# Doubling the share of last-tile gathers in the second GNN layer that are served on chip by one-hot matmuls: group spacing, far-row load timing and offset table

A Trainium2 kernel in raw Bass, reviewed for correctness before it was run.

## The reference

~~~python
import numpy as np
import jax
import jax.numpy as jnp
def _softmax(x, axis=-1):
    return jax.nn.softmax(x, axis=axis)
def _gelu(x):
    return jax.nn.gelu(x, approximate=True)
def _silu(x):
    return jax.nn.silu(x)
def _sigmoid(x):
    return jax.nn.sigmoid(x)
def _layernorm(x, axis=-1, eps=1e-05):
    m = jnp.mean(x, axis=axis, keepdims=True)
    v = jnp.var(x, axis=axis, keepdims=True)
    return (x - m) / jnp.sqrt(v + eps)
def _scatter_add(tgt, idx, src, axis=0):
    return tgt.at[idx].add(src)
def _segment_sum(src, seg, n):
    return jax.ops.segment_sum(src, seg, n)
kernel_name = 'mk_gnn_resnorm_d2_gnn_r8_81a827'
def setup_inputs(seed: int=0):
    np.random.seed(seed)
    _w = jnp.asarray
    def _rec_inputs():
        import jax
        import jax.numpy as jnp
        _gk = jax.random.key(seed)
        x = -0.000202 + 1 * jax.random.normal(jax.random.fold_in(_gk, 1), (6250, 128), jnp.float32)
        src = jax.random.randint(jax.random.fold_in(_gk, 2), (100000,), 0, 6250, jnp.int32)
        dst = jax.random.randint(jax.random.fold_in(_gk, 3), (100000,), 0, 6250, jnp.int32)
        _o = jnp.argsort(dst, stable=True)
        src = src[_o]
        dst = dst[_o]
        edge_attr_128 = -8.62073e-06 + 0.999901 * jax.random.normal(jax.random.fold_in(_gk, 12), (100000, 128), jnp.float32)
        edge_type_100 = jax.random.randint(jax.random.fold_in(_gk, 14), (100000,), 0, 100, jnp.int32)
        return (x, src, dst, edge_attr_128, edge_type_100)
    x, src, dst, edge_attr_128, edge_type_100 = _rec_inputs()
    def _L0_gnn_setup():
        import jax, jax.numpy as jnp
        import numpy as np
        N_NODES, N_EDGES = (6250, 31250)
        IN_FEAT, OUT_FEAT, NUM_RELS, NUM_HEADS = (128, 128, 100, 4)
        key = jax.random.key(seed)
        ks = jax.random.split(key, 7)
        h = jax.random.normal(ks[0], (N_NODES, OUT_FEAT), dtype=jnp.float32)
        e = jax.random.normal(ks[1], (N_EDGES, IN_FEAT), dtype=jnp.float32)
        fc_w = jax.random.normal(ks[2], (NUM_HEADS * OUT_FEAT, IN_FEAT), dtype=jnp.float32) * 0.05
        attn = jax.random.normal(ks[3], (NUM_RELS, NUM_HEADS, OUT_FEAT), dtype=jnp.float32) * 0.05
        rel = jax.random.randint(ks[4], (N_EDGES,), 0, NUM_RELS, dtype=jnp.int64)
        src = jax.random.randint(ks[5], (N_EDGES,), 0, N_NODES, dtype=jnp.int64)
        dst = jax.random.randint(ks[6], (N_EDGES,), 0, N_NODES, dtype=jnp.int64)
        return {'h': h, 'e': e, 'fc_w': fc_w, 'attn': attn, 'rel': rel, 'src': src, 'dst': dst}
    _L0_gnn_all = _L0_gnn_setup()
    _L0_gnn_in = {k: v for k, v in _L0_gnn_all.items() if k in ('fc_w', 'attn')}
    del _L0_gnn_all
    def _L1_gnn_setup():
        import jax, jax.numpy as jnp
        import numpy as np
        N_NODES = 6250
        N_EDGES = 200000
        D = 128
        NEG_SLOPE = 0.01
        key = jax.random.key(seed)
        ks = jax.random.split(key, 8)
        features = jax.random.normal(ks[0], (N_NODES, D), dtype=jnp.float32)
        edge_index = jax.random.randint(ks[1], (2, N_EDGES), 0, N_NODES, dtype=jnp.int64)
        W = jax.random.normal(ks[2], (D, D), dtype=jnp.float32) * (1.0 / np.sqrt(D))
        b = jax.random.normal(ks[3], (D,), dtype=jnp.float32) * 0.01
        a1_w = jax.random.normal(ks[4], (D,), dtype=jnp.float32) * (1.0 / np.sqrt(D))
        a1_b = jax.random.normal(ks[5], (1,), dtype=jnp.float32) * 0.01
        a2_w = jax.random.normal(ks[6], (D,), dtype=jnp.float32) * (1.0 / np.sqrt(D))
        a2_b = jax.random.normal(ks[7], (1,), dtype=jnp.float32) * 0.01
        return {'features': features, 'edge_index': edge_index, 'W': W, 'b': b, 'a1_w': a1_w, 'a1_b': a1_b, 'a2_w': a2_w, 'a2_b': a2_b}
    _L1_gnn_all = _L1_gnn_setup()
    _L1_gnn_in = {k: v for k, v in _L1_gnn_all.items() if k in ('W', 'b', 'a1_w', 'a1_b', 'a2_w', 'a2_b')}
    del _L1_gnn_all
    return {'x': x, 'src': src, 'dst': dst, 'edge_attr_128': edge_attr_128, 'edge_type_100': edge_type_100, 'L0_gnn_fc_w': _L0_gnn_in['fc_w'], 'L0_gnn_attn': _L0_gnn_in['attn'], 'L1_gnn_W': _L1_gnn_in['W'], 'L1_gnn_b': _L1_gnn_in['b'], 'L1_gnn_a1_w': _L1_gnn_in['a1_w'], 'L1_gnn_a1_b': _L1_gnn_in['a1_b'], 'L1_gnn_a2_w': _L1_gnn_in['a2_w'], 'L1_gnn_a2_b': _L1_gnn_in['a2_b']}
def reference(x, src, dst, edge_attr_128, edge_type_100, L0_gnn_fc_w, L0_gnn_attn, L1_gnn_W, L1_gnn_b, L1_gnn_a1_w, L1_gnn_a1_b, L1_gnn_a2_w, L1_gnn_a2_b):
    import jax
    import jax.numpy as jnp
    def _L0_gnn_ref(h, e, fc_w, attn, rel, src, dst):
        import jax, jax.numpy as jnp
        import numpy as np
        N_NODES, N_EDGES = (6250, 31250)
        IN_FEAT, OUT_FEAT, NUM_RELS, NUM_HEADS = (128, 128, 100, 4)
        num_heads, out_feat = (attn.shape[1], attn.shape[2])
        f = (e @ fc_w.T).reshape(-1, num_heads, out_feat)
        w = attn[rel]
        feat = jnp.sum(jax.nn.leaky_relu(w * f, negative_slope=0.2), axis=1)
        msg = h[src] + feat
        return jax.ops.segment_sum(msg, dst, num_segments=h.shape[0])
    def _L1_gnn_ref(features, edge_index, W, b, a1_w, a1_b, a2_w, a2_b):
        import jax, jax.numpy as jnp
        import numpy as np
        N_NODES = 6250
        N_EDGES = 200000
        D = 128
        NEG_SLOPE = 0.01
        n = features.shape[0]
        h = features @ W.T + b
        s1 = h @ a1_w + a1_b[0]
        s2 = h @ a2_w + a2_b[0]
        src = edge_index[0]
        dst = edge_index[1]
        e = s1[src] + s2[dst]
        e = jnp.where(e >= 0, e, NEG_SLOPE * e)
        m = jax.ops.segment_max(e, src, num_segments=n)
        ex = jnp.exp(e - m[src])
        denom = jax.ops.segment_sum(ex, src, num_segments=n)
        att = ex / denom[src]
        out = jax.ops.segment_sum(att[:, None] * h[dst], src, num_segments=n)
        return out
    edge_index = jnp.stack([src, dst])
    x = _layernorm(x + _L0_gnn_ref(x, edge_attr_128, L0_gnn_fc_w, L0_gnn_attn, edge_type_100, src, dst), axis=-1)
    x = _layernorm(x + _L1_gnn_ref(x, edge_index, L1_gnn_W, L1_gnn_b, L1_gnn_a1_w, L1_gnn_a1_b, L1_gnn_a2_w, L1_gnn_a2_b), axis=-1)
    return x
_drawn_inputs = setup_inputs
def setup_inputs(seed=0):
    import zlib
    import numpy as np
    out = dict(_drawn_inputs(seed))
    spreads = {}
    factors = {'L1_gnn_b': 5.977}
    for name, (base, spread) in spreads.items():
        noise = np.random.default_rng([zlib.crc32(name.encode()), seed]).standard_normal(out[name].shape)
        drawn = base * np.exp(spread * noise) if base else spread * noise
        out[name] = jnp.asarray(drawn.astype(out[name].dtype))
    for name, factor in factors.items():
        out[name] = (out[name] * factor).astype(out[name].dtype)
    return out
~~~

## The kernel before

This version passed the check below.

Parts that the change does not touch are left out, as marked.

~~~python
from contextlib import ExitStack
import concourse.bass as bass
from concourse import mybir
ALU = mybir.AluOpType
ACT = mybir.ActivationFunctionType
AX = mybir.AxisListType
F32 = mybir.dt.float32
BF16 = mybir.dt.bfloat16
I32 = mybir.dt.int32
U16 = mybir.dt.uint16
F16 = mybir.dt.float16
F32R = mybir.dt.float32r
P = 128
N = 6250
E = 100000
NP = P * -(-N // P)
BN = 122
BMUL, BSHIFT = 2149, 18
NS = -(-N // BN)
NX = NS * BN
NLAST = N - (NS - 1) * BN
PMAIN = 112
CHUNKS = [(q, min(q + 8, NS)) for q in range(0, NS, 8)]
RUNS = [(0, 32), (32, 44), (44, NS)]
EARLY = RUNS[1][1]
TAIL = 48
BY_DVE = [q for q in range(NS) if (q % 4 == 3 if q < RUNS[0][1] else q % 2 == 1)]
BY_ACT = [q for q in range(NS) if q not in BY_DVE]
HC = 4
HCHUNKS = NS // HC
TG = 4
X_DVE = 3
GE = TG * P
G0 = 4 * -(-E // (4 * GE))
EP = G0 * GE
T0 = G0 * TG
HALF = T0 // 2
G1 = 8 * -(-(G0 + NS) // 8)
G1_LEAST = 8 * -(-G0 // 8)
T1 = G1 * TG
W = 64
NREL, NH = 100, 4
D4 = NH * P
SLOTS = 4
S1 = 8
LAG = 5
AHEAD = 5
I1_FIRST = G1_LEAST - 2 * 8 + AHEAD
D1 = 4
HROW = P + 2
HX = P + 3
OROW = P + 1
BIG = 1.0e30
SLOPE0, SLOPE1, EPS = 0.2, 0.01, 1e-5
J = 32
PARTS3 = 3
RSLOTS = 4
RLAG = 3
CH = -(-T1 // P)
NEAR_W = 5
NEAR_FIRST = 11
NEAR_PER = 4
NEAR_BACK = 0
NEAR_N = CH * P // (NEAR_PER * TG)
TS = CH * P * P
TRASH = 2 * TS
MAX_PASSES = max(-(-NP // W), GE // J)
PASS_IN = 16 * TG * G0 // SLOTS
PASS_SC = 16 * G0 // SLOTS
PAIR_BITS = 10
OH_ACT = list(range(5, NS, 6))
LOW_BITS = 12
def build(nc, x, x_t, e, src_pg, dst_pg, dst_g, rel_g, fcT, attn, WT, Wn, b, a1, a1b, a2, a2b, out):
    with ExitStack() as ctx:
        def sb(name, shape, dt=F32):
            return ctx.enter_context(nc.sbuf_tensor(name, shape, dt))
        def sem(name):
            return ctx.enter_context(nc.semaphore(name))
        def sems(name, n):
            return [sem(f"{name}{i}") for i in range(n)]
        base_dram = nc.dram_tensor("base_dram", (2, G0), I32).ap()
        table = nc.dram_tensor("sorted_edges", (TRASH + NS * J, 1), F32).ap()
        h_dram = nc.dram_tensor("h_rows", (NX + 1, HROW), F32).ap()
        h_blocks = h_dram[0:NX, :].rearrange("(b p) k -> p b k", p=BN)
        near_dram = nc.dram_tensor("near_records", (NEAR_N, P), I32).ap()
        near_row = near_dram.rearrange("m r -> (m r)")
        far_dram = nc.dram_tensor("far_rows", ((NEAR_N + 1) * P, HROW), F32).ap()
        loc_dram = nc.dram_tensor("sorted_sources", (TS // GE, GE), BF16).ap()
        iota_i = sb("iota_i", [P, 2 * P], I32)
        iota_row = sb("iota_row", [P, P])
        iota_ci = sb("iota_ci", [P, 1], I32)
        iota_col = sb("iota_col", [P, 1])
        neg_col = sb("neg_col", [P, 1])
        ident = sb("ident", [P, P])
        ident_b = sb("ident_b", [P, P], BF16)
        tri = sb("tri", [P, P])
        tri_b = sb("tri_b", [P, P], BF16)
        tri_high = sb("tri_high", [P, P], BF16)
        pair_col = sb("pair_col", [P, NS // 2], BF16)
        odd_b = sb("odd_b", [P, T0], BF16)
        neg_row = sb("neg_row", [P, NS])
        sel = sb("sel", [P, 2 * NS - 1], BF16)
        ones = sb("ones", [P, P])
        neg_big = sb("neg_big", [P, 1])
        eps_col = sb("eps_col", [P, 1])
        fc_sb = sb("fc_sb", [P, D4])
        at_p = sb("at_p", [NREL, 2, D4], F32R)
        w_out = sb("w_out", [P, P])
        wt_sb = sb("wt_sb", [P, HX])
# ... lines 110 to 162 left out
        msg = room[:, e_end:].rearrange("p (s u k) -> p s u k", s=2, u=TG)
        rel_sb = sb("rel_sb", [NREL, 2, GE], I32)
        rel_abs = sb("rel_abs", [NREL, GE])
        rel_oh = sb("rel_oh", [NREL, 2, GE], F32R)
        boh = sb("boh", [P, 2, TG, NS])
        joh = sb("joh", [P, 2, TG, J])
# ... lines 169 to 210 left out
        near_raw, near_dst = [w_flat[:, 2 * GE + j * P:2 * GE + (j + 1) * P].bitcast(I32) for j in (NEAR_W, NEAR_W + 1)]
        near_off, far_off = [rel_abs[:, j * NEAR_PER * NEAR_N:(j + 1) * NEAR_PER * NEAR_N].bitcast(I32) for j in range(2)]
        near_off_v, far_off_v = [f.rearrange("p (m c) -> p m c", c=NEAR_PER)[:, :, NEAR_PER - 1] for f in (near_off, far_off)]
        near_at = S1 * GE // 2 + SLOTS * GE
        near_bf, near_lo, near_in, near_b, far_idx = [
            accT[:, near_at + j * NEAR_N:near_at + (j + 1) * NEAR_N] for j in range(5)]
        spare = e_end + HROW
        near_pw, far_n = room[:, spare:spare + NEAR_W], room[:, spare + NEAR_W:spare + NEAR_W + 1]
        trips, far_col = [room[:, spare + NEAR_W + j:spare + NEAR_W + j + 1].bitcast(I32) for j in (1, 2)]
        near_b, far_idx = near_b.bitcast(I32), far_idx.bitcast(I32)
        neg_near = accT[:, near_at + 5 * NEAR_N:near_at + 13 * NEAR_N].rearrange("p (m w) -> p m w", w=8)
        near_gap = boh[:, :, :, :].rearrange("p s u k -> p (s u k)").bitcast(BF16)[:, 0:NEAR_W * P].rearrange(
            "p (w r) -> p w r", w=NEAR_W)
        loc_b = hs[:, :, :].rearrange("p a k -> p (a k)")[:, GE:GE + CH * P // 2].bitcast(BF16)
        loc_row = z[:, 1, :, :].rearrange("p a k -> p (a k)").bitcast(BF16).rearrange("p (s k) -> p s k", s=RSLOTS)
        at_f, at_r = z_flat[0:NREL, 0:D4], z_flat[0:NREL, D4:2 * D4]
        pos = [y_flat[:, 0:T0], z_flat[:, 0:T0]]
        hs_flat = hs[:, :, :].rearrange("p a k -> p (a k)")
# ... lines 229 to 234 left out
        both = z_flat[:, 0:CH * P].bitcast(I32)
        near_sd = sd.rearrange("p (m r) -> p m r", r=NEAR_PER * TG)[:, :, NEAR_PER * TG - 1]
        near_both = both.rearrange("p (m r) -> p m r", r=NEAR_PER * TG)[:, :, NEAR_PER * TG - 1]
        msg_flat = msg[:, :, :, :].rearrange("p s u k -> p (s u k)")
        blk_f, live = [msg_flat[:, j * G1:(j + 1) * G1] for j in range(2)]
# ... lines 240 to 254 left out
        FP = [ctx.enter_context(nc.psum_tensor(f"FP{i}", [P, 2, 512], F32)) for i in range(2)]
        WP = [ctx.enter_context(nc.psum_tensor(f"WP{i}", [P, 512], F32)) for i in range(2)]
# ... lines 257 to 261 left out
        EPS_T = ctx.enter_context(nc.psum_tensor("EP", [P, 512], F32))
        AP_ = ctx.enter_context(nc.psum_tensor("AP", [P, 512], F32))
# ... lines 264 to 268 left out
        def is_near(g):
            return g % NEAR_PER == NEAR_PER - 1 and g >= NEAR_FIRST
        def near_count(g):
            return g - (NEAR_FIRST - NEAR_PER)
        def sums_of(k):
            return (AP_[:, 0:OROW], FP[1][:, 1, 0:OROW])[k % 2]
# ... lines 275 to 408 left out
        NLOADS = 12
# ... lines 410 to 412 left out
        def group_count(eng):
            eng.wait_ge(s_count, 1)
            return eng.value_load(more_groups[0:1, 0:1], min_val=0, max_val=G1 - G1_LEAST)
        def landed(g, k):
            return 16 * TG + (g - k) * (6 if is_near(k + 2 * S1) else 8)
        def trip_count(eng):
            eng.wait_ge(s_trips, 1)
            return eng.value_load(trips[0:1, 0:1], min_val=1, max_val=NEAR_N)
        def meet(eng, p):
            eng.sem_inc(pass_end, 1)
# ... lines 423 to 426 left out
        def _(sp):
# ... lines 428 to 454 left out
            def group(g, k, lead):
# ... lines 456 to 461 left out
                sp.dma_start(rel_sb[:, k % 2, :],
                             rel_g[bass.ds(g, 1), :].to_broadcast([NREL, GE])).then_inc(rel_in[k % 2], 16)
            with sp.Fori(0, pass_count(sp)) as p:
                for k in range(SLOTS):
# ... lines 466 to 484 left out
            for c in range(HCHUNKS):
                sp.wait_ge(n_hb, HC * (c + 1))
                sp.dma_start(h_blocks[0:PMAIN, HC * c:HC * (c + 1), :],
                             h_sb[0:PMAIN, HC * c:HC * (c + 1), 0:HROW]).then_inc(h_out, 16)
                if c == HCHUNKS // 2:
                    sp.wait_ge(s_loc, 1)
                    sp.dma_start(loc_dram.rearrange("g (u r) -> (g u) r", r=P).rearrange("(c p) r -> p c r", p=P),
                                 loc_b.rearrange("p (c r) -> p c r", r=P)).then_inc(loc_out, 16)
                    sp.dma_start(near_dram.rearrange("(c a) r -> a c r", c=CH),
                                 loc_i[NEAR_PER * TG - 1:P:NEAR_PER * TG, :].rearrange("p (c r) -> p c r", r=P)).then_inc(near_out, 16)
            sp.wait_ge(loc_out, 16)
            sp.wait_ge(near_out, 16)
            for k in range(RSLOTS):
                sources(k, k, True)
            n_trips = trip_count(sp)
            sp.sem_inc(far_put, 16)
            with sp.Fori(0, n_trips) as j:
                sp.wait_ge(far_landed, j * 16 + 16)
                sp.dma_start(far_dram[bass.ds(j * P + P, P), :], far_got).then_inc(far_put, 16)
                sp.wait_ge(far_put, j * 16 + 32)
                sp.sem_inc(sp_turn, 1)
            def near_records(g):
                if not isinstance(g, int) or g > NEAR_FIRST:
                    sp.wait_ge(near_shifted, g - NEAR_FIRST)
                sp.dma_start(near_raw[0:BN, :],
                             near_row[bass.ds((g - (NEAR_PER - 1)) * (P // NEAR_PER), P)].rearrange("(o r) -> o r", o=1)
                             .to_broadcast([BN, P])).then_inc(near_loaded, 16)
            def far_row(g):
                r = sp.value_load(far_off[0:1, bass.ds(g, 1)], min_val=0, max_val=NEAR_N * P)
                if not isinstance(g, int) or g > NEAR_FIRST:
                    sp.wait_ge(near_added, g - NEAR_FIRST)
                sp.dma_start(far_rows, far_dram[bass.ds(r, P), :]).then_inc(far_loaded, 16)
            def near_loads(g, k, base):
                if is_near(base + k + 2):
                    near_records(g + 2)
                if is_near(base + k - NEAR_BACK):
                    far_row(g - NEAR_BACK)
            more = group_count(sp)
            for g in range(RSLOTS, G1_LEAST - S1):
                sources(g, g % S1, False)
                near_loads(g, g % S1, g - g % S1)
            with sp.Fori(G1_LEAST - S1, sp.snap(more + (G1_LEAST - S1 + 1)), S1) as i:
                for k in range(S1):
                    sources(i + k, k, False)
                    near_loads(i + k, k, G1_LEAST - S1)
            sp.wait_ge(h_out, 16 * HCHUNKS)
            sp.wait_ge(h_small, 16 * HCHUNKS)
            for q0, q1 in CHUNKS:
                full = min(q1, NS - 1)
                sp.wait_ge(fin_act, sum(q < q1 for q in BY_ACT))
                sp.wait_ge(fin_dve, sum(q < q1 for q in BY_DVE))
                sp.dma_start(out[q0 * BN:full * BN, :].rearrange("(b p) k -> p b k", p=BN)[0:PMAIN, :, :],
                             xn[0:PMAIN, q0:full, :]).then_inc(s_out, 16)
            sp.dma_start(out[(NS - 1) * BN:N, :], xn[0:NLAST, NS - 1, :]).then_inc(s_out, 16)
            sp.wait_ge(s_out, 16 * (len(CHUNKS) + 1))
        @block.gpsimd
        def _(pool):
            pool.iota(iota_i[:, :], pattern=[[1, 2 * P]], base=0, channel_multiplier=0).then_inc(s_iota, 1)
            pool.iota(iota_ci[:, :], pattern=[[0, 1]], base=0, channel_multiplier=1).then_inc(s_iota, 1)
            pool.memset(zero, 0.0).then_inc(s_clear, 1)
            pool.memset(one_row[:, :], 1.0).then_inc(s_clear, 1)
            pool.memset(off[:, :], 0.0).then_inc(s_clear, 1)
            pool.memset(pos[0], 0.0).then_inc(s_clear, 1)
            pool.memset(s1t[:, :], 0.0).then_inc(s_clear, 1)
            pool.wait_ge(s_const, 2)
            pool.memset(pos[1], 0.0).then_inc(s_clear, 1)
            pool.wait_ge(s_filled, 48)
            def group(g, k, lead):
                if not lead:
                    pool.wait_ge(agg_done, g - SLOTS + 1)
                    pool.sem_inc(pool_turn, 1)
                for u in range(TG):
                    pool.indirect_dma_start(xg[:, k, u, 0:P], None, x[:, :], bass.IndirectOffsetOnAxis(
                        ap=pk[:, g, u:u + 1], axis=0)).then_inc(xg_in[k], 16)
            def scatter(g, k, lead):
                pool.wait_ge(r_copied, g + 1)
                if k:
                    pool.wait_ge(sc_in[k - 1], PASS_SC * p + 16 + (g - k) * 4)
                elif not lead:
                    pool.wait_ge(sc_in[SLOTS - 1], PASS_SC * p + g * 4)
                pool.sem_inc(pool_turn, 1)
                pool.indirect_dma_start(table[:, :], bass.IndirectOffsetOnAxis(ap=spot_i[:, g:g + 1], axis=0),
                                        runs[:, k, :], None).then_inc(sc_in[k], 16)
            with pool.Fori(0, pass_count(pool)) as p:
                for k in range(SLOTS):
                    group(k, k, True)
                    if k >= RLAG:
                        scatter(k - RLAG, k - RLAG, True)
                for g in range(SLOTS, G0):
                    group(g, g % SLOTS, False)
                    scatter(g - RLAG, (g - RLAG) % SLOTS, False)
# ... lines 576 to 595 left out
            def late_group1(g, k):
# ... lines 597 to 599 left out
                for u in range(TG - is_near(k + 2 * S1)):
                    pool.indirect_dma_start(hg[k][:, u, :], None, h_dram[:, :], bass.IndirectOffsetOnAxis(
                        ap=idx1[:, k, u:u + 1], axis=0)).then_inc(g_in[k], 16)
            more = group_count(pool)
            for k in range(S1):
                group1(k, k, True)
# ... lines 606 to 612 left out
            for g in range(S1, I1_FIRST):
                group1(g, g % S1, False)
            for g in range(I1_FIRST, G1_LEAST - S1):
                late_group1(g, g % S1)
            with pool.Fori(G1_LEAST - S1, pool.snap(more + (G1_LEAST - S1 + 1)), S1) as i:
                for k in range(S1):
                    late_group1(i + k, k)
# ... lines 620 to 627 left out
        def _(act):
# ... lines 629 to 652 left out
            def relation(g, k, lead):
# ... lines 654 to 656 left out
                nc.scalar.activation(rel_abs[:, :], rel_sb[:, k % 2, :], ACT.Abs,
                                     bias=neg_col[0:NREL, :]).then_inc(rel_absd, 1)
                act.wait_ge(rel_absd, g + 1)
                if k >= 2 or not lead:
# ... lines 661 to 676 left out
            def window_gap(g, k, lead):
                if not (lead and k == 0):
                    act.wait_ge(doh_ready, g)
                for u in range(TG):
                    ins = nc.scalar.activation(win_gap[:, u, :], iota_row[:, 0:W], ACT.Abs,
                                               bias=dloc[:, g * TG + u:g * TG + u + 1], scale=-1.0)
                ins.then_inc(gap_made, 1)
# ... lines 684 to 762 left out
            def near_onehot(g, k):
                act.wait_ge(near_shifted, near_count(g))
                for w in range(NEAR_W):
                    ins = nc.scalar.activation(near_gap[0:BN, w, :], near_dst[0:BN, :], ACT.Abs,
                                               bias=neg_near[0:BN, :, :].rearrange("p m w -> p (m w)")[:, bass.ds((g - (NEAR_PER - 1)) * (8 // NEAR_PER) + w, 1)])
                ins.then_inc(near_gapped, NEAR_PER)
                act.wait_ge(near_gapped, near_count(g))
                if not isinstance(g, int) or g > NEAR_FIRST:
                    act.wait_ge(near_done, g - NEAR_FIRST)
                nc.scalar.activation(near_oh[0:BN, :, :], near_gap[0:BN, :, :], ACT.Relu, bias=1.0,
                                     scale=-1.0).then_inc(near_hot, NEAR_PER)
            def step1(g, k, lead, ahead=True, near=True):
                if near and is_near(k + 5 + (0 if lead else 2 * S1)):
# ... lines 776 to 781 left out
                if not (lead and k == 0):
                    decays(g - 1, (k - 1) % S1, lead)
            more = group_count(act)
            tail = act.snap(more + (G1_LEAST - S1))
            act.wait_ge(l1_ready, 1)
            for k in range(AHEAD):
# ... lines 788 to 794 left out
            for k in range(S1):
                block_s1(k + AHEAD, (k + AHEAD) % S1, k < S1 - AHEAD)
                step1(k, k, True)
            for g in range(S1, G1_LEAST - 2 * S1):
                block_s1(g + AHEAD, (g + AHEAD) % S1, False)
                step1(g, g % S1, False)
            with act.Fori(G1_LEAST - 2 * S1, act.snap(more + (G1_LEAST - 2 * S1 + 1)), S1) as i:
                for k in range(S1):
                    idx(i + k + AHEAD, (k + AHEAD) % S1)
# ... lines 804 to 841 left out
        def _(pe):
# ... lines 843 to 960 left out
            pe.wait_ge(near_base, 2)
            pe.matmul(WP[1][:, NEAR_N:NEAR_N + 1], ones[:, :], far_n[:, :], start=True, stop=True).then_inc(near_rep, 1)
            pe.wait_ge(s_trips, 1)
            def rows(g, k, lead):
# ... lines 965 to 991 left out
            def near_gather(g):
# ... lines 993 to 996 left out
                for w in range(NEAR_W):
                    mm = pe.matmul(near_p, near_oh[0:BN, w, :], arena[0:BN, bass.ds(r + w * HX, HROW)],
                                   start=(w == 0), stop=(w == NEAR_W - 1))
                mm.then_inc(near_done, NEAR_PER)
            def step1(g, k, lead, ahead=True, near=True):
                if ahead:
# ... lines 1003 to 1025 left out
        def _(dve):
# ... lines 1027 to 1045 left out
            v.tensor_scalar(ident[:, :], iota_row[:, :], iota_col[:, 0:1], None, ALU.is_equal)
            v.tensor_scalar(cen[:, :], iota_row[:, :], iota_col[:, 0:1], None, ALU.is_equal)
            v.tensor_scalar(ident_b[:, :], iota_row[:, :], iota_col[:, 0:1], None, ALU.is_equal)
            v.tensor_scalar(tri[:, :], iota_row[:, :], iota_col[:, 0:1], None, ALU.is_gt)
            link(v.tensor_scalar(tri_b[:, :], iota_row[:, :], iota_col[:, 0:1], None, ALU.is_gt))
            v.tensor_scalar(cen[:, :], cen[:, :], 1.0 / P, None, ALU.subtract)
            cols = ident_b[:, 0:NS].rearrange("p (m c) -> p m c", c=2)
            v.tensor_scalar(neg_row[:, :], iota_row[:, 0:NS], -1.0, None, ALU.mult)
            v.tensor_scalar(tri_high[:, :], tri_b[:, :], float(1 << PAIR_BITS), None, ALU.mult)
            v.scalar_tensor_tensor(pair_col[:, :], cols[:, :, 1], float(1 << PAIR_BITS), cols[:, :, 0], ALU.mult,
                                   ALU.add)
            dve.wait_ge(s_src, 16)
# ... lines 1058 to 1061 left out
            for q in [q for q in range(NS) if q not in OH_ACT]:
                v.tensor_scalar(onehot[:, q, :], bk_b[:, :], float(q), None, ALU.is_equal).then_inc(s_oh, 1)
                if q == NS // 2:
                    dve.wait_ge(s_win, 16)
# ... lines 1066 to 1076 left out
            v.tensor_scalar(pk[:, :, :].rearrange("p g u -> p (g u)"), src_i[:, :], N - 1, None, ALU.min)
            v.scalar_tensor_tensor(t_b[:, :], bk_i[:, :], float(BN), src_i[:, :], ALU.mult, ALU.subtract)
            link(v.tensor_scalar(t_a[:, :], dst_i[:, :], 256, P - 1, ALU.mult, ALU.add))
            v.tensor_tensor(pay[:, :], t_a[:, :], t_b[:, :], ALU.add)
# ... lines 1081 to 1092 left out
            link(v.tensor_tensor_scan(cum[:, :], one_row[:, :], cc[:, :], 0.0, ALU.mult, ALU.add))
            link(v.tensor_scalar(tot_i[:, :], cum[:, T0 - 1:T0], 1.0, float(GE - 1), ALU.max, ALU.add))
            link(v.tensor_scalar(tot_i[:, :], tot_i[:, :], 9, 9, ALU.arith_shift_right, ALU.logical_shift_left))
            v.tensor_copy(pad_f[:, :], tot_i[:, :]).then_inc(s_pad, 1)
# ... lines 1097 to 1107 left out
            link(v.tensor_reduce(long_all[:, :], AP_[:, 0:NS], AX.X, ALU.max))
            link(v.tensor_scalar(run_passes[:, :], long_all[:, :], float(J - 1), None, ALU.add))
            link(v.tensor_scalar(run_passes[:, :], run_passes[:, :], J.bit_length() - 1, None, ALU.arith_shift_right))
            link(v.tensor_tensor(passes[:, :], passes[:, :], run_passes[:, :], ALU.max))
            v.tensor_scalar(shift[:, :], passes[:, :], float(J), float(J), ALU.mult, ALU.subtract).then_inc(s_passes, 1)
            dve.wait_ge(s_passes, 1)
            link(v.scalar_tensor_tensor(first[:, :], first[:, :], shift[0:NS, 0:1], trash[:, :], ALU.add, ALU.subtract))
# ... lines 1115 to 1119 left out
            v.tensor_scalar(spot_i[:, :], spot_m[:, :], trash[:, 0:1], None, ALU.add)
            link(v.tensor_scalar(ge[:, :], iota_i[0:NS, 0:G1], float(GE), None, ALU.mult))
            v.tensor_scalar(ge[:, :], ge[:, :], end_f[:, 0:1], None, ALU.is_ge).then_inc(s_ge, 1)
            dve.wait_ge(s_wa, 1)
# ... lines 1124 to 1138 left out
            v.tensor_scalar(start_b[:, :], start_b[:, :], -2.0 * BIG, BIG, ALU.mult, ALU.add)
            v.tensor_scalar(blk_i[:, :], blk_f[:, :], float(OROW), None, ALU.mult).then_inc(s_blk, 1)
            link(v.tensor_scalar(live[:, :], blk_f[:, :], float(NS), None, ALU.is_lt))
            link(v.tensor_reduce(n_live[:, :], live[:, :], AX.X, ALU.add))
            link(v.tensor_scalar(more_groups[:, :], n_live[:, :], float(S1 - 1), None, ALU.add))
            link(v.tensor_scalar(more_groups[:, :], more_groups[:, :], S1.bit_length() - 1, S1.bit_length() - 1,
                                 ALU.arith_shift_right, ALU.logical_shift_left))
            v.tensor_scalar(more_groups[:, :], more_groups[:, :], G1_LEAST, None, ALU.subtract).then_inc(s_count, 1)
            def members_of(m):
                if m >= 4:
                    dve.wait_ge(s_picked, m - 3)
                v.tensor_scalar(in_pair[m // 2 % 2], pair_b, float(m), None, ALU.is_equal).then_inc(s_member, 1)
            members_of(0)
            for m in range(NS // 2):
# ... lines 1153 to 1173 left out
            def records(g, k, lead):
                if not (lead and k < 2):
                    dve.wait_ge(r_done, g - 1)
                v.tensor_tensor(joh[:, k % 2, :, :], iota_row[:, 0:J].rearrange("p (o w) -> p o w", o=1)
                                .to_broadcast([P, TG, J]),
                                rank[:, bass.ds(g * TG, TG)].rearrange("p (u o) -> p u o", o=1)
# ... lines 1180 to 1230 left out
            with dve.Fori(0, pass_count(dve)) as p:
# ... lines 1232 to 1239 left out
                dve.wait_ge(gap_made, G0)
                v.tensor_scalar(dloc[:, :], dloc[:, :], float(W), None, ALU.subtract).then_inc(win_step, 1)
                dve.wait_ge(joh_ready, G0)
                v.tensor_scalar(rank[:, :], rank[:, :], float(J), None, ALU.add).then_inc(win_step, 1)
                v.tensor_scalar(spot[:, :], spot[:, :], float(J), None, ALU.subtract).then_inc(win_step, 1)
                v.tensor_scalar(left[:, :], left[:, :], float(J), None, ALU.add).then_inc(win_step, 1)
                dve.wait_ge(win_step, 7 * p + 4)
                v.scalar_tensor_tensor(spot_m[:, :], left[:, :], 0.0, spot[:, :], ALU.is_gt,
# ... lines 1248 to 1305 left out
            dve.wait_ge(t_cast, 1)
            v.tensor_scalar(sd, both, 8, None, ALU.arith_shift_right).then_inc(s_dec, 1)
            link(v.tensor_scalar(ss, both, 255, P - 1, ALU.bitwise_and, ALU.bitwise_xor))
            dve.wait_ge(s_loc, 1)
            dve.wait_ge(near_out, 16)
            v.tensor_copy(ssf, ss).then_inc(s_ssf, 1)
            dve.wait_ge(n_s1t, 1)
            v.tensor_copy(s1t[:, 0:BN], EPS_T[0:NS, 0:BN]).then_inc(n_s1c, 1)
            dve.wait_ge(n_s1g, 1)
            v.tensor_copy(WP[0][:, 0:P], iota_row[:, :])
            v.tensor_copy(WP[0][:, P:P + 1], iota_col[:, :])
            v.memset(top[:, :], -BIG)
            link(v.tensor_copy(s1g[:, :], AP_[:, 0:G1]))
            link(v.tensor_copy(s1_parts[:, :, 0], s1g[:, :]))
            link(v.tensor_tensor(s1_rest, s1g[:, :], s1_parts[:, :, 0], ALU.subtract))
            link(v.tensor_copy(s1_parts[:, :, 1], s1_rest))
            link(v.tensor_tensor(s1_rest, s1_rest, s1_parts[:, :, 1], ALU.subtract))
            v.tensor_copy(s1_parts[:, :, 2], s1_rest).then_inc(l1_ready, 1)
            dve.wait_ge(l1_ready, 1)
            dve.wait_ge(s_dec, 1)
            link(v.tensor_scalar(near_b[:, :], near_sd, BMUL, None, ALU.mult))
            link(v.tensor_scalar(near_b[:, :], near_b[:, :], BSHIFT, None, ALU.arith_shift_right))
            link(v.tensor_scalar(near_b[:, :], near_b[:, :], NS - NEAR_W, None, ALU.min))
            v.tensor_copy(near_bf[:, :], near_b[:, :]).then_inc(near_base, 1)
            v.memset(near_off[:, :], 0)
            v.memset(far_off[:, :], 0)
            link(v.tensor_scalar(near_pw[:, :], iota_row[:, 0:NEAR_W], float(-BN), iota_col[:, 0:1], ALU.mult,
                                 ALU.subtract))
            v.tensor_scalar(near_off_v, near_b[0:NREL, :], HX, None, ALU.mult)
            dve.wait_ge(near_rep, 1)
            link(v.tensor_scalar(near_bf[:, :], WP[1][:, 0:NEAR_N], float(BN), None, ALU.mult))
            v.tensor_tensor(near_lo[:, :], near_sd, near_bf[:, :], ALU.subtract)
            link(v.tensor_tensor(neg_near[:, :, 0:NEAR_W],
                                 near_pw[:, :].rearrange("p (o w) -> p o w", o=1).to_broadcast([P, NEAR_N, NEAR_W]),
                                 near_bf[:, :].rearrange("p (m o) -> p m o", o=1).to_broadcast([P, NEAR_N, NEAR_W]),
                                 ALU.subtract))
            link(v.tensor_scalar(near_in[:, :], near_lo[:, :], float(NEAR_W * BN), None, ALU.is_lt))
            link(v.scalar_tensor_tensor(near_in[:, :], near_lo[:, :], 0.0, near_in[:, :], ALU.is_ge, ALU.mult))
            link(v.scalar_tensor_tensor(near_in[:, :], near_both, 0.0, near_in[:, :], ALU.is_gt, ALU.is_gt))
            link(v.tensor_reduce(far_n[:, :], near_in[:, :], AX.X, ALU.add))
            dve.sem_inc(near_base, 1)
            link(v.scalar_tensor_tensor(near_lo[:, :], near_sd, float(-NX), near_in[:, :], ALU.add, ALU.mult))
            v.tensor_scalar(far_idx[:, :], near_lo[:, :], float(NX), None, ALU.add)
            dve.wait_ge(near_rep, 2)
            link(v.tensor_scalar(far_n[:, :], WP[1][:, NEAR_N:NEAR_N + 1], 1.0, None, ALU.min))
            v.tensor_scalar(far_off_v, iota_row[0:NREL, 1:NEAR_N + 1], far_n[0:NREL, 0:1], float(P), ALU.mult, ALU.mult)
            link(v.tensor_scalar(trips[:, :], far_n[:, :], float(NEAR_N - 1), 1.0, ALU.mult, ALU.add))
            dve.sem_inc(s_trips, 1)
            def members(g, k, lead):
                dve.wait_ge(loc_in[k % RSLOTS], 16 + (g - k % RSLOTS) * (16 // RSLOTS))
                v.tensor_tensor(mT[:, k % SLOTS, :], loc_row[:, k % RSLOTS, :], WP[0][:, P:P + 1].to_broadcast([P, GE]),
                                ALU.is_equal).then_inc(mT_ready, 1)
            def update(g, k, lead):
                r = dve.value_load(blk_i[0:1, bass.ds(g, 1)], min_val=0, max_val=NS * OROW)
                dve.wait_ge(step_done, g + 5)
                dve.wait_ge(decay_ready, g + 1)
                if not (lead and k == 0):
                    dve.wait_ge(st_ready, g)
                v.scalar_tensor_tensor(o_all[:, bass.ds(r, OROW)], o_all[:, bass.ds(r, OROW)], decay[:, k % SLOTS:k % SLOTS + 1],
                                       sums_of(k), ALU.mult, ALU.add).then_inc(st_ready, 1)
            def edge_parts(g, k, lead):
                dve.wait_ge(step_done, g + 2)
                v.tensor_reduce(sm[:, :, :], back_of(k).rearrange("p (u c a) -> p u c a", c=2, a=PARTS3), AX.X,
                                ALU.add).then_inc(sm_read, 1)
            def edge_sum(g, k, lead, at):
                dve.wait_ge(sm_read, g + 1)
                v.tensor_tensor(el[:, 0, :], sm[:, :, 0],
                                hg_all[:, bass.ds(at, 1), :, P + 1].rearrange("p o u -> p (o u)"),
                                ALU.add).then_inc(edge_summed, 1)
            def edge_lrelu(g, k, lead):
                dve.wait_ge(edge_summed, g + 1)
                v.scalar_tensor_tensor(el[:, 1, :], el[:, 0, :], SLOPE1, el[:, 0, :], ALU.mult,
                                       ALU.max).then_inc(edge_sloped, 1)
            def edge_shift(g, k, lead):
                dve.wait_ge(edge_sloped, g + 1)
                if k >= 2 or not lead:
                    dve.wait_ge(pr_ready, g - 1)
                v.tensor_tensor(ed[:, k % 2, :], el[:, 1, :], sm[:, :, 1], ALU.subtract).then_inc(ed_ready, 1)
            def maximum(g, k, lead):
                dve.wait_ge(pen_ready, g + 1)
                dve.wait_ge(step_done, g if not lead or k else 1)
                dve.sem_inc(dve_turn, 1)
                v.tensor_tensor_reduce(junk[:, :], pen[:, k % SLOTS, :], rows_of(k), 1.0, -BIG, ALU.add, ALU.max,
                                       vmax[:, :]).then_inc(v_done, 1)
            def max_old(g, k, lead):
                if k >= 1 or not lead:
                    dve.wait_ge(m_ready, g)
                v.tensor_tensor(top_old[:, :], top[:, :], start_b[:, bass.ds(g, 1)].to_broadcast([P, 2]),
                                ALU.min).then_inc(old_ready, 1)
            def max_raw(g, k, lead):
                dve.wait_ge(v_done, g + 1)
# ... lines 1397 to 1421 left out
            def near_shift(g):
                dve.wait_ge(near_loaded, near_count(g) * (16 // NEAR_PER))
                if not isinstance(g, int) or g > NEAR_FIRST:
                    dve.wait_ge(near_gapped, g - NEAR_FIRST)
                v.tensor_scalar(near_dst[0:BN, :], near_raw[0:BN, :], 8, None,
                                ALU.arith_shift_right).then_inc(near_shifted, NEAR_PER)
            def near_add(g, at):
                dve.wait_ge(near_done, near_count(g))
                dve.wait_ge(far_loaded, near_count(g) * (16 // NEAR_PER))
                dve.wait_ge(step_done, g - 3)
                v.tensor_tensor(hg_all[:, bass.ds(at, 1), TG - 1, :].rearrange("p o k -> p (o k)"), near_p, far_rows,
                                ALU.add).then_inc(near_added, NEAR_PER)
            def step1(g, k, lead, at, edge_at, ahead=True, near=2, near_slot=None):
                prev = None if lead and k < 2 else (g - 2, (k - 2) % S1, lead)
# ... lines 1436 to 1487 left out
            mine = [[q for q in BY_DVE if q0 <= q < q1] for q0, q1 in RUNS]
            more = group_count(dve)
            tail = dve.snap(more + (G1_LEAST - TAIL))
            members(0, 0, True)
            members(1, 1, True)
            for k in range(S1):
                step1(k, k, True, k, k - 2)
            for g in range(S1, G1_LEAST - TAIL - S1):
                step1(g, g % S1, False, g % S1, (g - 2) % S1)
            with dve.Fori(G1_LEAST - TAIL - S1, dve.snap(more + (G1_LEAST - TAIL - S1 + D1 + 1)), D1) as i:
                half = dve.snap(i & (S1 - D1))
                other = dve.snap(S1 - 2 - half)
                for k in range(D1):
                    step1(i + k, k, False, half + k, half + (k - 2) if k >= 2 else other + k, True, 2,
# ... lines 1502 to 1529 left out
            def average(q0, q1):
# ... lines 1531 to 1535 left out
                moments(q0, q1)
            dve.wait_ge(st_ready, dve.snap(more + G1_LEAST))
            average(*RUNS[2])
            rates(3, slice(*RUNS[2]))
# ... lines 1540 to 1542 left out
def kernel(x, src, dst, edge_attr_128, edge_type_100, L0_gnn_fc_w, L0_gnn_attn, L1_gnn_W, L1_gnn_b, L1_gnn_a1_w,
# ... lines 1544 to 1555 left out
    arrays = {
# ... lines 1557 to 1563 left out
        "fcT": np.asarray(L0_gnn_fc_w).T,
        "attn": np.asarray(L0_gnn_attn).reshape(NREL, D4),
        "WT": np.asarray(L1_gnn_W).T,
        "Wn": np.asarray(L1_gnn_W),
# ... lines 1568 to 1572 left out
    args = [nc.dram_tensor(k, a.shape, mybir.dt.from_np(a.dtype), kind="ExternalInput").ap()
            for k, a in arrays.items()]
    args.append(nc.dram_tensor("out_x2", (N, P), F32, kind="ExternalOutput").ap())
# ... lines 1576 to 1579 left out
~~~

## The change

In the second layer, some edge groups fetch only three of their four tiles with indirect DMAs. The fourth tile is built on chip by one-hot matmuls over a five-block window, plus a row block from `far_dram` for edges outside the window. The change does this for every second group instead of every fourth, to take more work off the GpSimd DMA queue. Far rows are requested one group later, with one closing request after the loop, and the far offset table is built from the 256-wide integer iota because it now has 128 entries.

~~~diff
--- before.py
+++ after.py
@@ -58,10 +58,10 @@
 RLAG = 3
 CH = -(-T1 // P)
 NEAR_W = 5
 NEAR_FIRST = 11
-NEAR_PER = 4
-NEAR_BACK = 0
+NEAR_PER = 2
+NEAR_BACK = 1
 NEAR_N = CH * P // (NEAR_PER * TG)
 TS = CH * P * P
 TRASH = 2 * TS
 MAX_PASSES = max(-(-NP // W), GE // J)
@@ -526,8 +526,9 @@
             with sp.Fori(G1_LEAST - S1, sp.snap(more + (G1_LEAST - S1 + 1)), S1) as i:
                 for k in range(S1):
                     sources(i + k, k, False)
                     near_loads(i + k, k, G1_LEAST - S1)
+            far_row(sp.snap(more + (G1_LEAST - 1)))
             sp.wait_ge(h_out, 16 * HCHUNKS)
             sp.wait_ge(h_small, 16 * HCHUNKS)
             for q0, q1 in CHUNKS:
                 full = min(q1, NS - 1)
@@ -1347,9 +1348,9 @@
             link(v.scalar_tensor_tensor(near_lo[:, :], near_sd, float(-NX), near_in[:, :], ALU.add, ALU.mult))
             v.tensor_scalar(far_idx[:, :], near_lo[:, :], float(NX), None, ALU.add)
             dve.wait_ge(near_rep, 2)
             link(v.tensor_scalar(far_n[:, :], WP[1][:, NEAR_N:NEAR_N + 1], 1.0, None, ALU.min))
-            v.tensor_scalar(far_off_v, iota_row[0:NREL, 1:NEAR_N + 1], far_n[0:NREL, 0:1], float(P), ALU.mult, ALU.mult)
+            v.tensor_scalar(far_off_v, iota_i[0:NREL, 1:NEAR_N + 1], far_n[0:NREL, 0:1], float(P), ALU.mult, ALU.mult)
             link(v.tensor_scalar(trips[:, :], far_n[:, :], float(NEAR_N - 1), 1.0, ALU.mult, ALU.add))
             dve.sem_inc(s_trips, 1)
             def members(g, k, lead):
                 dve.wait_ge(loc_in[k % RSLOTS], 16 + (g - k % RSLOTS) * (16 // RSLOTS))
~~~

## The check

The check is the build for the chip, then a run in the instruction-level simulator with its race detector on. The run must end, and the outputs must be finite and agree with the reference within bounds. The ways it can end:

A. it passes
B. a data race: two accesses to the same memory (SBUF, PSUM or DRAM) that nothing orders, a PSUM bank conflict among them
C. a semaphore race: a wait that different increments can meet, or an increment or clear that is not ordered with a wait and can change what the wait sees
D. deadlock or hang: instructions wait on each other for ever, whether the build finds the cycle, the simulator stops, or the run times out
E. NaN or inf turns up in an output or on the way
F. wrong values: finite, but they differ from the reference by more than the check allows
G. a read of memory that was never written or still holds another tile's data, or an access out of bounds
H. the build refuses the kernel: no space, an operand or instruction that the hardware rules do not allow, or a check of the builder such as low-precision accumulation
I. the chip stops the program with an error

## The review, before the run

**Sizes.** `G1_LEAST` = 200, `S1` = 8 and `CH` = 8. `NEAR_N` rises from 64 to 128.

- `near_dram` takes `loc_i[7:128:8]`, which is 16 partitions by 8 chunks, or 128 rows. Row m holds tile 8m+7, the last tile of group 2m+1. The read `(g - 1) * 64` gives the same row. Safe.
- `near_off` and `far_off` take 256 columns each of the 512 in `rel_abs`. Safe.
- `neg_near` is indexed at `(g-1)*4 + w`, which is 8m+w. Safe.
- The carve-out in `accT` now ends at 4096 + 13·128 = 5760. The width of `accT` is not shown; about one column per node would hold it.
- `iota_row` has 128 columns, so `1:NEAR_N + 1` would overrun it. `iota_i` has 256. The largest offset is 128·128, equal to the `value_load` bound and inside the `(NEAR_N + 1) * P` rows. Safe.

**Near-path counts.** `near_count(11)` = 2 and `near_count(13)` = 4, with increments of 2. DMA waits use `near_count(g) * 8`, so 16 per load. These agree.

**Far rows.** `far_row(g-1)` first fires at SP iteration 12, for group 11. Group 191 is taken at k = 0 of the dynamic loop. The last group, 199 + more, is odd and is covered by the new `far_row(sp.snap(more + (G1_LEAST - 1)))`. Safe.

**Extra record load.** `is_near(base + k + 2)` is now true at k = 7, so the last trip loads records for group 201 + more. The read stays inside `near_dram`. Its wait, `near_shifted >= 190 + more`, is met by the last real group. No wait on that load is visible, so later reuse of `near_raw`'s bytes would be a smaller risk.

**Progress.** `near_dst`, `near_oh` and `near_p` are single buffers now turned over every two groups. `near_onehot(13)` runs in ACT step 8 and waits for the PE gather of group 11. The PE and DVE offsets are not shown. The visible `step_done` waits leave room, but a cycle cannot be excluded.

**Least trusted: slot 1 of the `hg` ring.** `NEAR_FIRST` stays 11. `is_near(g)` is `g % 2 == 1 and g >= 11`, so group 9 is not a near group. The ACT lead test confirms this: at k = 4 it evaluates `is_near(9)`, which is false.

The landing count decides by slot instead: `16 * TG + (g - k) * (6 if is_near(k + 2 * S1) else 8)`. For k = 1 it evaluates `is_near(17)`, which is true, so every group in slot 1 after the first is counted as three gathers.

With the old spacing the near slots were 3 and 7, whose second-round groups 11 and 15 are both near. The slot rule and the group rule agreed there. Now slots 1, 3, 5 and 7 are near, and group 9 breaks the agreement.

- If `group1` uses the group number, group 9 issues four gathers. `g_in[1]` reaches 64 + 64 = 128, while `landed(9, 1)` = 64 + 48 = 112. Any three of the four DMAs, or parts of all four, can meet that wait. At group 17 the wait is 160 and the true total is 176, so the shortfall of 16 persists for the rest of the run. The Trainium skill's page "DMA: Bandwidth & Descriptors" says DMAs on one queue complete without order and that intermediate semaphore values do not show which bytes have landed. The wait is ambiguous, and the following read of `hg` slot 1 is unordered with the last gather.
- If `group1` uses the slot rule outside the lead, group 9 issues three gathers. No near tile fills column 3, which keeps group 1's rows. The result is finite but wrong.

Both branches are faults. `group1` is called only with integer g, including the lead, so testing the group number is more natural, and the semaphore case is likelier. `NEAR_FIRST = 9` would make the two rules agree.

**Numerics.** The one-hot arithmetic is unchanged, and the offsets are small integers that fp32 holds exactly.

Chances: A 0.07, B 0.22, C 0.35, D 0.10, E 0.01, F 0.19, G 0.03, H 0.02, I 0.01.

Forecast: C

## The result

The version failed with a semaphore race.

~~~text
SemaphoreRace: PE (I-28533) waits for semaphore $215 g_in1 >= 112, which can be met by Pool (I-7375) (incremented it to 80), Pool (I-7378) (incremented it to 96), Pool (I-7381) (incremented it to 112) and also by Pool (I-7378) (incremented it to 96), Pool (I-7381) (incremented it to 112), Pool (I-7384) (incremented it to 128): on hardware the wait may pass after either.
~~~

## The repair

A later version passed the same check. Against the failing version:

~~~diff
--- before.py
+++ after.py
@@ -52,19 +52,19 @@
 OROW = P + 1
 BIG = 1.0e30
 SLOPE0, SLOPE1, EPS = 0.2, 0.01, 1e-5
 J = 32
 PARTS3 = 3
 RSLOTS = 4
 RLAG = 3
 CH = -(-T1 // P)
 NEAR_W = 5
-NEAR_FIRST = 11
+NEAR_FIRST = 9
 NEAR_PER = 2
 NEAR_BACK = 1
 NEAR_N = CH * P // (NEAR_PER * TG)
 TS = CH * P * P
 TRASH = 2 * TS
 MAX_PASSES = max(-(-NP // W), GE // J)
 PASS_IN = 16 * TG * G0 // SLOTS
 PASS_SC = 16 * G0 // SLOTS
 PAIR_BITS = 10
@@ -522,18 +522,20 @@
             more = group_count(sp)
             for g in range(RSLOTS, G1_LEAST - S1):
                 sources(g, g % S1, False)
                 near_loads(g, g % S1, g - g % S1)
             with sp.Fori(G1_LEAST - S1, sp.snap(more + (G1_LEAST - S1 + 1)), S1) as i:
                 for k in range(S1):
                     sources(i + k, k, False)
                     near_loads(i + k, k, G1_LEAST - S1)
             far_row(sp.snap(more + (G1_LEAST - 1)))
+            sp.wait_ge(near_loaded, sp.snap((more + near_count(G1_LEAST + 1)) * (16 // NEAR_PER)))
+            sp.sem_inc(sp_turn, 1)
             sp.wait_ge(h_out, 16 * HCHUNKS)
             sp.wait_ge(h_small, 16 * HCHUNKS)
             for q0, q1 in CHUNKS:
                 full = min(q1, NS - 1)
                 sp.wait_ge(fin_act, sum(q < q1 for q in BY_ACT))
                 sp.wait_ge(fin_dve, sum(q < q1 for q in BY_DVE))
                 sp.dma_start(out[q0 * BN:full * BN, :].rearrange("(b p) k -> p b k", p=BN)[0:PMAIN, :, :],
                              xn[0:PMAIN, q0:full, :]).then_inc(s_out, 16)
             sp.dma_start(out[(NS - 1) * BN:N, :], xn[0:NLAST, NS - 1, :]).then_inc(s_out, 16)
~~~

## Which parts matter

Each of these was run through the same check:

- only the part of the repair at lines 61 to 61 (from `NEAR_FIRST = 11`) of the failing version: failed with a semaphore race ("SemaphoreRace: The program ends on core 0 but no engine of the core is ordered after these semaphore increments. Wait for each on core 0 before the program ends (a plain Pool drain also waits for Pool's own DMAs): /   semaphore $141 e_in1: SP (I-3108) (incremented it to 1616)")
- only the part of the repair at lines 531 to 531 (from `sp.wait_ge(h_out, 16 * HCHUNKS)`) of the failing version: failed with a semaphore race, as before

## Why

The fault is a disagreement between two rules for how many gathers a group issues. The wait value comes from the slot: `return 16 * TG + (g - k) * (6 if is_near(k + 2 * S1) else 8)`. The number of gathers issued for group 9 follows the group, as the message shows. The two rules agree only if every group from the second round of a near slot onward is itself near.

Before the change, `is_near` required `g % 4 == 3` and `g >= 11`. The near slots were 3 and 7. Their second-round groups, 11 and 15, were both near, so the rules agreed.

With `NEAR_PER = 2`, slots 1, 3, 5 and 7 are near. `NEAR_FIRST` stayed at 11, so group 9, the second-round group of slot 1, is not near.

- Group 1 issues four gathers and brings `g_in1` to 64.
- Group 9 also issues four. The message lists Pool increments to 80, 96, 112 and 128.
- For slot 1, `is_near(17)` is true, so `landed(9, 1)` is 64 + 8·6 = 112. PE waits for exactly that value.

Three of the four increments reach 112, and the four gathers can complete in different orders. The message gives two sets: the increments to 80, 96 and 112, or those to 96, 112 and 128.

By the same arithmetic, the error persists. At group 17 the wait is 160 while the gathers add up to 176. The run stopped at the first case.

`NEAR_FIRST = 9` removes this race. Group 9 becomes near, and with three gathers `g_in1` totals 112, which equals `landed(9, 1)`. Second-round groups 9, 11, 13 and 15 are now all near. This is a cure, because the wait now needs every gather issued so far.

That line alone still failed, with a different semaphore race: at program end no engine was ordered after certain increments. The lines added before `sp.wait_ge(h_out, 16 * HCHUNKS)` are therefore also needed. On their own they leave the `g_in1` race as it was.

They fit a second consequence of `NEAR_PER = 2`. At k = 7 of the last trip, `is_near(base + k + 2)` is now true, so SP loads records for group 201 + more, which no group uses. With the old spacing, 201 was not near and there was no such load.

The new wait covers that load exactly. `near_count(201)` is 194, so the wait is (194 + more)·8. The loads for odd groups 9 to 201 + more number 97 + more/2, at 16 each, which is the same total. The wait orders the stray load, so it is more than a way to quiet the check.

The printed end-of-program message names `e_in1`, at 1616. That is (194 + 8)·8, the total of `near_loaded` if `more` is 8, which suggests that both names stand for one semaphore; the declarations are left out, so this is not shown. The two added lines were not run apart, so whether `sp.sem_inc(sp_turn, 1)` is needed is open.

`NEAR_BACK = 1`, the closing `far_row` call and the `iota_i` operand stay unchanged in the passing version. They did not cause the failure.

## On a chip

The `g_in1` race could do harm on a chip: PE could pass the wait while one of group 9's gathers, or parts of several, had not landed, and read old rows from slot 1 of `hg`. This rests on the code and on the Trainium skill's page "DMA: Bandwidth & Descriptors", which says DMAs on one queue need not complete in order and that an intermediate semaphore value does not show which bytes have landed. For the end-of-program increments, nothing shown settles whether a chip would suffer.

## The review in hindsight

The review was right, and gave the numbers of the message in advance: "`g_in[1]` reaches 64 + 64 = 128, while `landed(9, 1)` = 64 + 48 = 112." The deciding step was to evaluate `is_near` both by group and by slot for each slot's second-round group, and to find that only group 9 differed. The message confirms its first branch, four gathers for group 9.

The review said "`NEAR_FIRST = 9` would make the two rules agree". That is true, but the run of that line alone still failed, at program end.

The review had found the stray load for group 201 + more and noted "No wait on that load is visible". It ranked this as a smaller risk about reuse of `near_raw`'s bytes. It did not consider that this load, for which nobody waits, leaves an increment unordered at the end of the program.

## What to carry to other kernels

When the spacing of a special case inside a ring changes, list the second-round group of each slot and evaluate every rule that decides counts, by group and by slot. Where DMAs are in flight together on one semaphore, the wait value and the number of DMAs issued must agree from the first group on, since a wait below their total can be met by different sets of them. Then follow any lookahead load to the last trip: a load for a group past the end still raises its semaphore, and some engine must be ordered after that increment before the program ends.
